# A change to a kernel

A Trainium2 kernel in Tile for eight cores. Each change is traced through the code before it is run; then its result is given, and at the end why.

## The inputs

From the reference program:

~~~python
kernel_name = 'mk_recurrent_d1_jaxref_r2_4894c2'
_drawn_inputs = setup_float32
def setup_float32(seed: int=0):
    np.random.seed(seed)
    _w = jnp.asarray
    def _L0_attn_setup():
        import jax, jax.numpy as jnp
        import numpy as np
        LN_EPS = 1e-05
        key = jax.random.key(0)
        ks = jax.random.split(key, 5)
        B, S, E, H = (4, 512, 512, 16)
        sd = E ** (-0.5)
        return {'x': jax.random.normal(ks[0], (B, S, E), jnp.float32), 'Wq': jax.random.normal(ks[1], (E, E), jnp.float32) * sd, 'Wk': jax.random.normal(ks[2], (E, E), jnp.float32) * sd, 'Wv': jax.random.normal(ks[3], (E, E), jnp.float32) * sd, 'bias_table': jax.random.normal(ks[4], (2 * S - 1, H), jnp.float32) * 0.02, 'ln_gamma': jnp.ones((E,), jnp.float32), 'ln_beta': jnp.zeros((E,), jnp.float32)}
    _L0_attn_in = _L0_attn_setup()
    def _L0_ffn_setup():
        import jax, jax.numpy as jnp
        import numpy as np
        import math
        BETA = 0.9
        THRESHOLD = 1.0
        NUM_STEPS = 5
        ALPHA = 2.0
        @jax.custom_vjp
        def spike_fn(u):
            return (u > 0).astype(u.dtype)
        def _spike_fwd(u):
            return (spike_fn(u), u)
        def _spike_bwd(u, g):
            s = jnp.pi / 2.0 * ALPHA * u
            return (g * (ALPHA / 2.0) / (1.0 + s * s),)
        spike_fn.defvjp(_spike_fwd, _spike_bwd)
        key = jax.random.key(0)
        k1, k2, k3 = jax.random.split(key, 3)
        n_embd = 512
        x = jax.random.normal(k1, (4, 1024, n_embd), dtype=jnp.float32)
        W_fc = jax.random.normal(k2, (4 * n_embd, n_embd), dtype=jnp.float32) / math.sqrt(n_embd)
        W_proj = jax.random.normal(k3, (n_embd, 4 * n_embd), dtype=jnp.float32) / math.sqrt(4 * n_embd)
        return {'x': x, 'W_fc': W_fc, 'W_proj': W_proj}
    _L0_ffn_in = _L0_ffn_setup()
    _d = {'L0_attn_x': _L0_attn_in['x'], 'L0_attn_Wq': _L0_attn_in['Wq'], 'L0_attn_Wk': _L0_attn_in['Wk'], 'L0_attn_Wv': _L0_attn_in['Wv'], 'L0_attn_bias_table': _L0_attn_in['bias_table'], 'L0_attn_ln_gamma': _L0_attn_in['ln_gamma'], 'L0_attn_ln_beta': _L0_attn_in['ln_beta'], 'L0_ffn_W_fc': _L0_ffn_in['W_fc'], 'L0_ffn_W_proj': _L0_ffn_in['W_proj']}
    _x0 = _d['L0_attn_x']
    _d['L0_attn_x'] = jax.random.normal(jax.random.fold_in(jax.random.key(0), 1), (8, 1024, 512), dtype=_x0.dtype)
    del _x0
    return _d
def setup_float32(seed=0):
    import zlib
    import numpy as np
    out = dict(_drawn_inputs(seed))
    spreads = {'L0_attn_ln_gamma': (1.0, 0.2), 'L0_attn_ln_beta': (0.0, 0.1)}
    factors = {'L0_attn_Wq': 6.036, 'L0_attn_Wk': 5.863}
    for name, (base, spread) in spreads.items():
        noise = np.random.default_rng([zlib.crc32(name.encode()), seed]).standard_normal(out[name].shape)
        drawn = base * np.exp(spread * noise) if base else spread * noise
        out[name] = jnp.asarray(drawn.astype(out[name].dtype))
    for name, factor in factors.items():
        out[name] = (out[name] * factor).astype(out[name].dtype)
    return out
def setup_inputs():
    return {k: jnp.asarray(v).astype(jnp.bfloat16) for k, v in setup_float32(0).items()}
~~~

## The kernel

This version passes the check below.

~~~python
import contextlib
import numpy as np
import concourse.bass as bass
import concourse.tile as tile
from concourse import mybir
from concourse.masks import make_identity
BF = mybir.dt.bfloat16
F32 = mybir.dt.float32
I32 = mybir.dt.int32
U16 = mybir.dt.uint16
AF = mybir.ActivationFunctionType
ALU = mybir.AluOpType
PSUM = bass.MemoryType.PSUM
DRAM = bass.MemoryType.DRAM
S, E, H, D, F = 1024, 512, 16, 32, 2048
NB, EK, FT = 8, 4, 16
SCALE = E ** -0.5
LN_EPS = 1e-5
SHIFT = 4.0
SUM_LO, SUM_HI = 1e-30, 1e30
XW = 1152
TABW = 1280
MESH = ("core_a", "core_b", "hbm")
def input_shard_spec():
    return {
        "L0_attn_x": (MESH, None, None),
        "L0_attn_Wq": (("core_a", "core_b"), "hbm"),
        "L0_attn_Wk": (("core_a", "core_b"), "hbm"),
        "L0_attn_Wv": (("core_a", "core_b"), "hbm"),
        "L0_ffn_W_fc": (MESH, None),
        "L0_ffn_W_proj": (None, MESH),
    }
def _spike_count(y):
    mem = np.float32(0.0)
    count = 0
    for _ in range(5):
        reset = np.float32(1.0) if mem - np.float32(1.0) > 0 else np.float32(0.0)
        mem = np.float32(np.float32(np.float32(0.9) * mem) + y) - reset
        count += int(mem - np.float32(1.0) > 0)
    return count
def _spike_thresholds():
    found = []
    for k in range(1, 6):
        lo, hi = np.float32(0.0), np.float32(2.0)
        while np.nextafter(lo, hi) < hi:
            mid = np.float32((lo + hi) / np.float32(2.0))
            if _spike_count(mid) >= k:
                hi = mid
            else:
                lo = mid
        found.append(float(lo))
    return found
def kernel(tc, ins, outs):
    nc = tc.nc
    out = outs[0]
    x_in = ins["L0_attn_x"]
    groups = [list(range(8))]
    thresholds = _spike_thresholds()
    levels = [(k / 5.0) / (1.0 + np.exp(-k / 5.0)) for k in range(1, 6)]
    with contextlib.ExitStack() as stack:
        pool = lambda name, bufs, **kw: stack.enter_context(tc.tile_pool(name=name, bufs=bufs, **kw))
        const = pool("const", 1)
        small = pool("small", 8)
        work = pool("work", 2)
        ppool = pool("p", 25)
        xtoep = pool("xtoep", 2)
        gat = pool("gat", 2)
        dram = pool("dram", 1, space=DRAM)
        sc_pool = pool("sc", 3, space=PSUM)
        misc_pool = pool("misc", 2, space=PSUM)
        def misc(shape, dt=F32):
            return misc_pool.tile(shape, dt, name="misc", tag="misc")
        x_sb = const.tile([128, NB, E], BF, name="x_sb")
        wsh = ppool.tile([128, 3, 256], BF, name="wsh", tag="p")
        for i, nm in enumerate("kqv"):
            nc.scalar.dma_start(out=wsh[:, i, :], in_=ins["L0_attn_W" + nm][:, :])
        for t in range(NB):
            nc.sync.dma_start(out=x_sb[:, t, :], in_=x_in[0, t * 128:(t + 1) * 128, :])
        tab = work.tile([128, 8, H], BF, name="tab", tag="tab", bufs=1)
        rows = 2 * 512 - 1
        nc.scalar.dma_start(out=tab[:, 0:7, :], in_=ins["L0_attn_bias_table"][0:896, :].rearrange("(a p) h -> p a h", p=128))
        nc.scalar.dma_start(out=tab[0:127, 7, :], in_=ins["L0_attn_bias_table"][896:rows, :])
        fsh = ppool.tile([128, 2, 512], BF, name="fsh", tag="p")
        nc.scalar.dma_start(out=fsh[:], in_=ins["L0_ffn_W_fc"][:, :].rearrange("(i p) c -> p i c", p=128))
        psh = ppool.tile([128, 4, 256], BF, name="psh", tag="p")
        nc.scalar.dma_start(out=psh[:], in_=ins["L0_ffn_W_proj"][:, :].rearrange("(a p) c -> p a c", p=128))
        gamma = const.tile([128, E], BF, name="gamma")
        beta = const.tile([128, E], BF, name="beta")
        for t, nm in ((gamma, "gamma"), (beta, "beta")):
            nc.scalar.dma_start(out=t[:], in_=ins["L0_attn_ln_" + nm][:].unsqueeze(0).broadcast_to([128, E]))
        ident = const.tile([128, 128], BF, name="ident")
        make_identity(nc, ident[:])
        flip = const.tile([128, 128], BF, name="flip")
        nc.vector.tensor_copy(flip[:], ident[:, ::-1])
        negone = const.tile([128, 128], BF, name="negone")
        nc.vector.memset(negone[:], -1.0)
        blk = const.tile([128, 128], BF, name="blk")
        nc.vector.memset(blk[:], 0.0)
        for j in range(4):
            nc.vector.memset(blk[32 * j:32 * j + 32, 32 * j:32 * j + 32], 1.0)
        nexpo = const.tile([128, 1], F32, name="nexpo")
        nc.gpsimd.memset(nexpo[:], -0.5)
        onecol = const.tile([128, 1], BF, name="onecol")
        nc.vector.memset(onecol[:], 1.0)
        def gather(dst, src):
            with tc.collective(replica_groups=groups, shared_outs=[dst[:]], sems=1) as cc:
                (recv,) = cc.sems
                inc = cc.remote_dma_broadcast_einops(dst[:], src, remote_sem=recv, repeat="R p f -> S p R f")
                cc.wait_inc(recv, inc, acquire=[dst[:]])
        wq_all = gat.tile([128, 8, 768], BF, name="wq_all", tag="big")
        wmine = ppool.tile([128, 3, 2, 128], BF, name="wmine", tag="p")
        ps = misc([128, 3, 2, 128], BF)
        for i in range(3):
            for j in range(2):
                nc.tensor.transpose(ps[:, i, j, :], wsh[:, i, j * 128:(j + 1) * 128], ident[:])
        nc.vector.tensor_copy(wmine[:], ps[:])
        gather(wq_all, wmine[:].rearrange("p i j c -> p (i j c)"))
        wview = wq_all[:].rearrange("p (a b) (i j c) -> p a b i j c", b=2, i=3, j=2)
        def wqkv(nm, g, e):
            return wview[:, g, e // 2, "kqv".index(nm), e % 2, :]
        xnT = const.tile([128, EK, S], BF, name="xnT")
        xnR = [ppool.tile([128, 2, 512], BF, name="xnR", tag="p") for _ in range(EK)]
        def norm_stats(src):
            st = small.tile([128, 6], F32, name="st", tag="st")
            nc.vector.bn_stats(st[:], src)
            mv = small.tile([128, 2], F32, name="mv", tag="mv")
            nc.vector.bn_aggr(mv[:], st[:])
            rstd = small.tile([128, 1], F32, name="rstd", tag="rstd")
            nc.gpsimd.tensor_scalar(rstd[:], mv[:, 1:2], LN_EPS, None, op0=ALU.add)
            nc.gpsimd.tensor_tensor(rstd[:], rstd[:], nexpo[:], op=ALU.pow)
            return mv, rstd
        for t in range(NB):
            mv, rstd = norm_stats(x_sb[:, t, :])
            xn = work.tile([128, E], BF, name="xn", tag="xn")
            nc.vector.tensor_scalar(xn[:], x_sb[:, t, :], mv[:, 0:1], rstd[:], op0=ALU.subtract, op1=ALU.mult)
            ps = sc_pool.tile([128, EK, 128], F32, name="xr", tag="sc")
            for e in range(EK):
                nc.tensor.matmul(ps[:, e, :], xn[:, e * 128:(e + 1) * 128], flip[:], start=e == 0, stop=e == EK - 1)
            for e in range(EK):
                nc.scalar.copy(xnR[e][:, t // 4, (t % 4) * 128:(t % 4 + 1) * 128], ps[:, e, :])
            ps = misc([128, EK, 128], BF)
            for e in range(EK):
                nc.tensor.transpose(ps[:, e, :], xn[:, e * 128:(e + 1) * 128], ident[:])
            nc.scalar.copy(xnT[:, :, t * 128:(t + 1) * 128], ps[:])
        kT = const.tile([128, 4, S], BF, name="kT")
        qT = const.tile([128, 4, S], BF, name="qT")
        kvar = const.tile([128, 4], F32, name="kvar")
        SH = {}
        def proj_k(g):
            for c in range(2):
                ps = misc([128, 512])
                for e in range(EK):
                    nc.tensor.matmul(ps[:], wqkv("k", g, e), xnR[e][:, c, :], start=e == 0, stop=e == EK - 1)
                nc.vector.tensor_copy(kT[:, g, c * 512:(c + 1) * 512], ps[:])
            junk = ppool.tile([128, S], BF, name="ksq", tag="p")
            ss = small.tile([128, 1], F32, name="ss", tag="ss")
            nc.scalar.activation(junk[:], kT[:, g, :], AF.Square, accum_out=ss[:])
            ssb = small.tile([128, 1], BF, name="ssb", tag="ssb")
            nc.vector.tensor_copy(ssb[:], ss[:])
            ps = misc([128, 1])
            nc.tensor.matmul(ps[:], blk[:], ssb[:], start=True, stop=True)
            nc.vector.tensor_scalar(kvar[:, g:g + 1], ps[:], SHIFT * SHIFT / (D * S), None, op0=ALU.mult)
        def proj_q(g, hf):
            cols = slice(hf * 512, hf * 512 + 512)
            ps = misc([128, 512])
            for e in range(EK):
                nc.tensor.matmul(ps[:], wqkv("q", g, e), xnT[:, e, cols], start=e == 0, stop=e == EK - 1)
            nc.vector.tensor_copy(qT[:, g, cols], ps[:])
            qsq = work.tile([128, 512], BF, name="qsq", tag="qsq", bufs=1)
            nc.vector.tensor_tensor(qsq[:], qT[:, g, cols], qT[:, g, cols], op=ALU.mult)
            ps2 = misc([128, 512])
            nc.tensor.matmul(ps2[:], blk[:], qsq[:], start=True, stop=True)
            sh = work.tile([128, 512], U16, name="shift", tag="shift", bufs=5)
            SH[(g, hf)] = sh[:].bitcast(BF)
            msq = work.tile([128, 512], BF, name="msq", tag="msq", bufs=1)
            nc.vector.tensor_scalar(msq[:], ps2[:], kvar[:, g:g + 1], None, op0=ALU.mult)
            half = work.tile([128, 512], U16, name="half", tag="half", bufs=1)
            nc.vector.tensor_scalar(half[:], msq[:].bitcast(U16), 1, None, op0=ALU.logical_shift_right)
            nc.vector.tensor_scalar(sh[:], half[:], float(0x1FBD), None, op0=ALU.add)
        V1 = const.tile([128, NB, H, 34], BF, name="V1")
        nc.gpsimd.memset(V1[:, :, :, 32:33], 1.0)
        def proj_v(tb):
            ps = misc([128, 512])
            for e in range(EK):
                nc.tensor.matmul(ps[:].rearrange("p (a c) -> p a c", a=4), xnR[e][:, tb // 4, (tb % 4) * 128:(tb % 4 + 1) * 128],
                                 wview[:, :, e // 2, 2, e % 2, :], start=e == 0, stop=e == EK - 1)
            nc.vector.tensor_copy(V1[:, tb, :, 0:32], ps[:].rearrange("p (h d) -> p h d", d=32))
        VP = []
        def prefix_v():
            Vp = gat.tile([128, NB - 1, E], BF, name="Vp", tag="big")
            VP.append(Vp)
            acc = ppool.tile([128, E], F32, name="vacc", tag="p")
            for i in range(7):
                v = V1[:, i, :, 0:32]
                av = acc[:].rearrange("p (h d) -> p h d", d=32)
                if i == 0:
                    nc.gpsimd.tensor_copy(av, v)
                else:
                    nc.gpsimd.tensor_tensor(av, av, v, op=ALU.add)
                nc.gpsimd.tensor_copy(Vp[:, i, :], acc[:])
        tabd = dram.tile([H, TABW], BF, name="tabd")
        def table():
            ps = misc([128, 8, 128], BF)
            for a in range(8):
                n = 128 if a < 7 else 127
                nc.tensor.transpose(ps[0:H, a, 0:n], tab[0:n, a, :], ident[0:n, 0:n])
            tabT = work.tile([H, TABW], BF, name="tabT", tag="tabT", bufs=1)
            flat = ps[0:H].rearrange("p a c -> p (a c)")
            nc.vector.tensor_copy(tabT[:, 0:rows], flat[:, 0:rows])
            nc.vector.tensor_copy(tabT[:, rows:TABW], flat[:, rows - 1:rows].broadcast_to([H, TABW - rows]))
            nc.sync.dma_start(out=tabd[:], in_=tabT[:])
        wfcT = const.tile([128, 8, EK * 256], BF, name="wfcT")
        wpT = const.tile([128, 8, 2 * E], BF, name="wpT")
        def share_fc():
            mine = ppool.tile([128, EK, 2, 128], BF, name="fmine", tag="p")
            for i in range(2):
                ps = misc([128, EK, 128], BF)
                for e in range(EK):
                    nc.tensor.transpose(ps[:, e, :], fsh[:, i, e * 128:(e + 1) * 128], ident[:])
                nc.vector.tensor_copy(mine[:, :, i, :], ps[:])
            gather(wfcT, mine[:].rearrange("p e i c -> p (e i c)"))
        def share_proj():
            mine = ppool.tile([128, 2, 4, 128], BF, name="pmine", tag="p")
            for i in range(2):
                ps = misc([128, 4, 128], BF)
                for a in range(4):
                    nc.tensor.transpose(ps[:, a, :], psh[:, a, i * 128:(i + 1) * 128], ident[:])
                nc.vector.tensor_copy(mine[:, i, :, :], ps[:])
            gather(wpT, mine[:].rearrange("p i a c -> p (i a c)"))
        o_bias = const.tile([128, NB, E], BF, name="o_bias")
        o_sb = const.tile([128, NB, E], BF, name="o_sb")
        def bias_pair(pr):
            ps = misc([128, NB, 2, 32])
            for jj in range(2):
                h = pr * 2 + jj
                xt = xtoep.tile([128, XW], BF, name="xt", tag="xt")
                src = bass.AP(tabd.tensor, tabd.offset + h * TABW, [[1, 128], [1, XW]])
                nc.sync.dma_start(out=xt[:], in_=src)
                for dd in range(0, -8, -1):
                    nb = NB + dd
                    nc.tensor.matmul(ps[:, 0:nb, jj, :], xt[:, (dd + 7) * 128:(dd + 8) * 128], V1[:, -dd:NB, h, 0:32],
                                     start=dd == 0, stop=False)
                nc.tensor.matmul(ps[:, 1:NB, jj, :], xt[:, 1024:1152], VP[0][:, :, h * 32:h * 32 + 32], start=False, stop=True)
            nc.vector.tensor_copy(o_bias[:, :, pr * 64:pr * 64 + 64], ps[:].rearrange("p s j d -> p s (j d)"))
        P = {}
        def burst(u, tb):
            hf, g = divmod(u, 4)
            pp = [ppool.tile([128, 2, 512], BF, name="p", tag="p") for _ in range(2)]
            P[(u, tb)] = pp
            sc = [sc_pool.tile([128, 2, 512], F32, name="sc", tag="sc") for _ in range(2)]
            for j in range(4):
                r = slice(32 * j, 32 * j + 32)
                nc.tensor.matmul(sc[j // 2][:, j % 2, :], kT[r, g, tb * 128:(tb + 1) * 128], qT[r, g, hf * 512:hf * 512 + 512],
                                 start=True, stop=False, tile_position=(32 * j, 0))
            for j in range(4):
                r = slice(32 * j, 32 * j + 1)
                nc.tensor.matmul(sc[j // 2][:, j % 2, :], negone[r, :], SH[(g, hf)][r, :],
                                 start=False, stop=True, tile_position=(32 * j, 0))
            for i in range(2):
                nc.scalar.activation(pp[i][:], sc[i][:], AF.Exp, scale=SCALE)
        rsum = const.tile([128, 2, H, 4], F32, name="rsum")
        def pv(u, i):
            hf, g = divmod(u, 4)
            ps = misc([128, 2, 4, 33])
            for jj in range(2):
                h = g * 4 + 2 * i + jj
                for sb in range(4):
                    for tb in range(NB):
                        nc.tensor.matmul(ps[:, jj, sb, :], P[(u, tb)][i][:, jj, sb * 128:(sb + 1) * 128], V1[:, tb, h, 0:33],
                                         start=tb == 0, stop=tb == NB - 1)
            h0 = g * 4 + 2 * i
            rs = rsum[:, hf, h0:h0 + 2, :]
            nc.vector.tensor_copy(rs, ps[:, :, :, 32])
            rcp = small.tile([128, 2, 4], F32, name="rcp", tag="rcp")
            nc.vector.reciprocal(rcp[:], rs)
            rb = rcp[:].unsqueeze(3).broadcast_to([128, 2, 4, 32])
            sl = (slice(None), slice(hf * 4, hf * 4 + 4), slice(h0 * 32, h0 * 32 + 64))
            ov = o_sb[sl].rearrange("p s (j d) -> p j s d", j=2)
            bv = o_bias[sl].rearrange("p s (j d) -> p j s d", j=2)
            tmp = work.tile([128, 2, 4, 32], F32, name="tmp", tag="tmp")
            nc.vector.tensor_tensor(tmp[:], ps[:, :, :, 0:32], rb, op=ALU.mult)
            nc.gpsimd.tensor_tensor(ov, bv, tmp[:], op=ALU.add)
        hT = {}
        def fc(hf, ft):
            if ft % 2 == 0:
                hT[(hf, ft // 2)] = ppool.tile([128, 2, 512], BF, name="hT", tag="p")
            ps = misc([128, 512])
            for e in range(EK):
                nc.tensor.matmul(ps[:], wfcT[:, ft // 2, e * 256 + (ft % 2) * 128:e * 256 + (ft % 2) * 128 + 128],
                                 xnT[:, e, hf * 512:hf * 512 + 512], start=e == 0, stop=e == EK - 1)
            u = work.tile([128, 512], BF, name="u", tag="u")
            nc.vector.tensor_scalar(u[:], ps[:], 0.0, None, op0=ALU.max)
            nc.gpsimd.tensor_tensor(hT[(hf, ft // 2)][:, ft % 2, :], u[:], u[:], op=ALU.mult)
        G = {}
        def proj(hf, tt):
            ps = misc([128, 512])
            for ft in range(FT):
                nc.tensor.matmul(ps[:], hT[(hf, ft // 2)][:, ft % 2, tt * 128:(tt + 1) * 128],
                                 wpT[:, ft // 2, (ft % 2) * E:(ft % 2 + 1) * E], start=ft == 0, stop=ft == FT - 1)
            y = ppool.tile([128, 512], F32, name="y", tag="p")
            nc.vector.tensor_copy(y[:], ps[:])
            gt = work.tile([128, E], BF, name="g", tag="g", bufs=4)
            G[hf * 4 + tt] = gt
            nc.vector.tensor_scalar(gt[:], y[:], thresholds[0], float(levels[0]), op0=ALU.is_gt, op1=ALU.mult)
            for k in range(1, 5):
                lv = work.tile([128, 512], BF, name="lv", tag="lv")
                nc.vector.tensor_scalar(lv[:], y[:], thresholds[k], float(levels[k]), op0=ALU.is_gt, op1=ALU.mult)
                nc.vector.tensor_tensor(gt[:], gt[:], lv[:], op=ALU.max)
        def normed(sb):
            mv, rstd = norm_stats(o_sb[:, sb, :])
            z = work.tile([128, E], BF, name="z", tag="z", bufs=3)
            nc.vector.tensor_scalar(z[:], o_sb[:, sb, :], mv[:, 0:1], rstd[:], op0=ALU.subtract, op1=ALU.mult)
            nc.vector.tensor_tensor(z[:], z[:], gamma[:], op=ALU.mult)
            nc.vector.tensor_tensor(z[:], z[:], beta[:], op=ALU.add)
            return z
        def finish(sb, z):
            fin = gat.tile([128, E], BF, name="fin", tag="fin")
            every = gat.tile([128, 8, E], BF, name="every", tag="big")
            nc.vector.tensor_tensor(z[:], z[:], G[sb][:], op=ALU.mult)
            nc.vector.tensor_tensor(fin[:], z[:], x_sb[:, sb, :], op=ALU.add)
            gather(every, fin[:])
            nc.sync.dma_start(out=out[:, sb * 128:(sb + 1) * 128, :].rearrange("r p e -> p r e"), in_=every[:])
        def check_sums():
            ok = work.tile([128, 128], F32, name="ok", tag="ok", bufs=1)
            rs = rsum[:].rearrange("p a h s -> p (a h s)")
            nc.vector.tensor_scalar(ok[:], rs, SUM_LO, None, op0=ALU.is_ge)
            nc.vector.scalar_tensor_tensor(ok[:], rs, SUM_HI, ok[:], op0=ALU.is_le, op1=ALU.mult)
            low = small.tile([128, 1], BF, name="low", tag="low", bufs=1)
            nc.vector.tensor_reduce(low[:], ok[:], axis=mybir.AxisListType.X, op=ALU.min)
            ps = misc([1, 1])
            nc.tensor.matmul(ps[:], low[:], onecol[:], start=True, stop=True)
            flag = small.tile([1, 1], I32, name="flag", tag="flag", bufs=1)
            nc.vector.tensor_copy(flag[:], ps[:])
            return flag
        def true_max_attention():
            with tc.For_i(0, NB, 1) as sb:
                qs = work.tile([128, 4, 128], BF, name="qs", tag="qsq", bufs=1)
                nc.vector.tensor_copy(qs[:], qT[:, :, bass.ds(sb * 128, 128)])
                slots = [ppool.tile([128, 2, 512], BF, name="slow_p", tag="p") for _ in range(4)]
                for h in range(H):
                    g, j = divmod(h, 4)
                    r = slice(32 * j, 32 * j + 32)
                    sc = sc_pool.tile([128, 2, 512], F32, name="sc", tag="sc")
                    for c in range(2):
                        nc.tensor.matmul(sc[:, c, :], qs[r, g, :], kT[r, g, c * 512:(c + 1) * 512],
                                         start=True, stop=True, tile_position=(32 * j, 0))
                    mx = small.tile([128, 1], F32, name="mx", tag="mx")
                    nc.vector.tensor_reduce(mx[:], sc[:].rearrange("p a c -> p (a c)"), axis=mybir.AxisListType.X, op=ALU.max)
                    nc.vector.tensor_scalar(mx[:], mx[:], -SCALE, None, op0=ALU.mult)
                    p, pT = slots[h % 2], slots[2 + h % 2]
                    nc.scalar.activation(p[:], sc[:], AF.Exp, scale=SCALE, bias=mx[:])
                    for c in range(2):
                        ps = misc([128, 4, 128], BF)
                        for i in range(4):
                            nc.tensor.transpose(ps[:, i, :], p[:, c, i * 128:(i + 1) * 128], ident[:])
                        nc.vector.tensor_copy(pT[:, c, :], ps[:].rearrange("p i c -> p (i c)"))
                    ps = misc([128, 33])
                    for tb in range(NB):
                        nc.tensor.matmul(ps[:], pT[:, tb // 4, (tb % 4) * 128:(tb % 4 + 1) * 128], V1[:, tb, h, 0:33],
                                         start=tb == 0, stop=tb == NB - 1)
                    rc = small.tile([128, 1], F32, name="rc", tag="rc")
                    nc.vector.reciprocal(rc[:], ps[:, 32:33])
                    sl = (slice(None), bass.ds(sb, 1), slice(h * 32, h * 32 + 32))
                    nc.vector.scalar_tensor_tensor(o_sb[sl].rearrange("p s d -> p (s d)"), ps[:, 0:32], rc[:],
                                                   o_bias[sl].rearrange("p s d -> p (s d)"), op0=ALU.mult, op1=ALU.add)
        proj_k(0)
        proj_q(0, 0)
        table()
        share_fc()
        share_proj()
        filler = []
        def add(cost, fn, *a, by=99):
            filler.append((cost, fn, a, by))
        for tb in range(NB):
            add(1.05, proj_v, tb, by=1)
        add(2.5, proj_k, 1, by=1)
        add(1.3, proj_q, 1, 0, by=1)
        add(0.0, prefix_v, by=1)
        add(1.8, bias_pair, 0, by=1)
        add(1.8, bias_pair, 1, by=1)
        for g in range(2, 4):
            add(2.5, proj_k, g, by=g)
            add(1.3, proj_q, g, 0, by=g)
            add(1.8, bias_pair, 2 * g - 2, by=g)
            add(1.8, bias_pair, 2 * g - 1, by=g)
        add(1.3, proj_q, 0, 1, by=4)
        add(1.8, bias_pair, 6, by=4)
        add(1.8, bias_pair, 7, by=4)
        for g in range(1, 4):
            add(1.3, proj_q, g, 1, by=4 + g)
            for ft in range(g * 4 - 4, g * 4):
                add(1.05, fc, 0, ft)
        for ft in range(12, 16):
            add(1.05, fc, 0, ft)
        total = sum(f[0] for f in filler)
        credit = 0.0
        def emit(i=0):
            nonlocal credit
            c, fn, a, by = filler.pop(i)
            credit -= c
            fn(*a)
        for u in range(8):
            while any(f[3] <= u for f in filler):
                emit(next(i for i, f in enumerate(filler) if f[3] <= u))
            for tb in range(NB):
                burst(u, tb)
                if u > 0 and tb in (0, 1):
                    pv(u - 1, tb)
                credit += total / 64.0
                while filler and credit >= filler[0][0]:
                    emit()
        pv(7, 0)
        pv(7, 1)
        while filler:
            emit()
        flag = check_sums()
        proj(0, 0)
        good = nc.values_load(flag[0:1, 0:1], min_val=0, max_val=128)
        with tc.If(good < 128):
            true_max_attention()
        z = normed(0)
        for sb in range(NB):
            if sb:
                z = normed(sb)
                if sb == 4:
                    for ft in range(FT):
                        fc(1, ft)
                proj(sb // 4, sb % 4)
            finish(sb, z)
~~~

## The check

Each version is built for the chip and then run in the instruction-level simulator with its race detector on. The run must end, and the outputs must be finite and agree with the reference within bounds. A version can fail by a data race, a semaphore race, a deadlock, NaN or inf, wrong values, a read of memory that it has not written, or a refusal by the build. The simulator fills memory that was never written with NaN and refuses most reads of bytes that still belong to an earlier tile. Tile gives a tile its slot at its first write; tiles of one tag take their slots in the order in which the code first writes them, while other ready work may be reordered; a deadlock over slots is found when the kernel is built.

## Change 1, to the kernel above

~~~diff
--- before.py
+++ after.py
@@ -62,7 +62,7 @@
         const = pool("const", 1)
         small = pool("small", 8)
         work = pool("work", 2)
-        ppool = pool("p", 25)
+        ppool = pool("p", 26)
         xtoep = pool("xtoep", 2)
         gat = pool("gat", 2)
         dram = pool("dram", 1, space=DRAM)
@@ -93,7 +93,7 @@
         flip = const.tile([128, 128], BF, name="flip")
         nc.vector.tensor_copy(flip[:], ident[:, ::-1])
         negone = const.tile([128, 128], BF, name="negone")
-        nc.vector.memset(negone[:], -1.0)
+        nc.vector.memset(negone[:], -1.0 / D)
         blk = const.tile([128, 128], BF, name="blk")
         nc.vector.memset(blk[:], 0.0)
         for j in range(4):
@@ -147,6 +147,7 @@
         kvar = const.tile([128, 4], F32, name="kvar")
         SH = {}
         def proj_k(g):
+            yield 2.1
             for c in range(2):
                 ps = misc([128, 512])
                 for e in range(EK):
@@ -154,20 +155,23 @@
                 nc.vector.tensor_copy(kT[:, g, c * 512:(c + 1) * 512], ps[:])
             junk = ppool.tile([128, S], BF, name="ksq", tag="p")
             ss = small.tile([128, 1], F32, name="ss", tag="ss")
-            nc.scalar.activation(junk[:], kT[:, g, :], AF.Square, accum_out=ss[:])
+            nc.vector.scalar_tensor_tensor(junk[:], kT[:, g, :], 1.0, kT[:, g, :], op0=ALU.mult, op1=ALU.mult, accum_out=ss[:])
             ssb = small.tile([128, 1], BF, name="ssb", tag="ssb")
             nc.vector.tensor_copy(ssb[:], ss[:])
+            yield 0.1
             ps = misc([128, 1])
             nc.tensor.matmul(ps[:], blk[:], ssb[:], start=True, stop=True)
             nc.vector.tensor_scalar(kvar[:, g:g + 1], ps[:], SHIFT * SHIFT / (D * S), None, op0=ALU.mult)
         def proj_q(g, hf):
+            yield 1.05
             cols = slice(hf * 512, hf * 512 + 512)
             ps = misc([128, 512])
             for e in range(EK):
                 nc.tensor.matmul(ps[:], wqkv("q", g, e), xnT[:, e, cols], start=e == 0, stop=e == EK - 1)
             nc.vector.tensor_copy(qT[:, g, cols], ps[:])
-            qsq = work.tile([128, 512], BF, name="qsq", tag="qsq", bufs=1)
+            qsq = work.tile([128, 512], BF, name="qsq", tag="qsq")
             nc.vector.tensor_tensor(qsq[:], qT[:, g, cols], qT[:, g, cols], op=ALU.mult)
+            yield 0.27
             ps2 = misc([128, 512])
             nc.tensor.matmul(ps2[:], blk[:], qsq[:], start=True, stop=True)
             sh = work.tile([128, 512], U16, name="shift", tag="shift", bufs=5)
@@ -180,6 +184,7 @@
         V1 = const.tile([128, NB, H, 34], BF, name="V1")
         nc.gpsimd.memset(V1[:, :, :, 32:33], 1.0)
         def proj_v(tb):
+            yield 1.05
             ps = misc([128, 512])
             for e in range(EK):
                 nc.tensor.matmul(ps[:].rearrange("p (a c) -> p a c", a=4), xnR[e][:, tb // 4, (tb % 4) * 128:(tb % 4 + 1) * 128],
@@ -187,6 +192,7 @@
             nc.vector.tensor_copy(V1[:, tb, :, 0:32], ps[:].rearrange("p (h d) -> p h d", d=32))
         VP = []
         def prefix_v():
+            yield 0.0
             Vp = gat.tile([128, NB - 1, E], BF, name="Vp", tag="big")
             VP.append(Vp)
             acc = ppool.tile([128, E], F32, name="vacc", tag="p")
@@ -229,19 +235,30 @@
             gather(wpT, mine[:].rearrange("p i a c -> p (i a c)"))
         o_bias = const.tile([128, NB, E], BF, name="o_bias")
         o_sb = const.tile([128, NB, E], BF, name="o_sb")
+        started = set()
+        def half_heads(t, pr, hf):
+            return t[:, hf * 4:hf * 4 + 4, pr * 64:pr * 64 + 64]
         def bias_pair(pr):
-            ps = misc([128, NB, 2, 32])
+            ps = None
             for jj in range(2):
                 h = pr * 2 + jj
                 xt = xtoep.tile([128, XW], BF, name="xt", tag="xt")
                 src = bass.AP(tabd.tensor, tabd.offset + h * TABW, [[1, 128], [1, XW]])
                 nc.sync.dma_start(out=xt[:], in_=src)
+                yield 0.9
+                if jj == 0:
+                    ps = misc([128, NB, 2, 32])
                 for dd in range(0, -8, -1):
                     nb = NB + dd
                     nc.tensor.matmul(ps[:, 0:nb, jj, :], xt[:, (dd + 7) * 128:(dd + 8) * 128], V1[:, -dd:NB, h, 0:32],
                                      start=dd == 0, stop=False)
                 nc.tensor.matmul(ps[:, 1:NB, jj, :], xt[:, 1024:1152], VP[0][:, :, h * 32:h * 32 + 32], start=False, stop=True)
             nc.vector.tensor_copy(o_bias[:, :, pr * 64:pr * 64 + 64], ps[:].rearrange("p s j d -> p s (j d)"))
+            started.add(pr)
+            for hf in range(2):
+                if (pr, hf) in started:
+                    ov = half_heads(o_sb, pr, hf)
+                    nc.gpsimd.tensor_tensor(ov, ov, half_heads(o_bias, pr, hf), op=ALU.add)
         P = {}
         def burst(u, tb):
             hf, g = divmod(u, 4)
@@ -253,7 +270,7 @@
                 nc.tensor.matmul(sc[j // 2][:, j % 2, :], kT[r, g, tb * 128:(tb + 1) * 128], qT[r, g, hf * 512:hf * 512 + 512],
                                  start=True, stop=False, tile_position=(32 * j, 0))
             for j in range(4):
-                r = slice(32 * j, 32 * j + 1)
+                r = slice(32 * j, 32 * j + 32)
                 nc.tensor.matmul(sc[j // 2][:, j % 2, :], negone[r, :], SH[(g, hf)][r, :],
                                  start=False, stop=True, tile_position=(32 * j, 0))
             for i in range(2):
@@ -261,27 +278,33 @@
         rsum = const.tile([128, 2, H, 4], F32, name="rsum")
         def pv(u, i):
             hf, g = divmod(u, 4)
-            ps = misc([128, 2, 4, 33])
+            pr = g * 2 + i
+            ps = None
             for jj in range(2):
-                h = g * 4 + 2 * i + jj
+                yield 0.85
+                if jj == 0:
+                    ps = misc([128, 2, 4, 33])
                 for sb in range(4):
                     for tb in range(NB):
-                        nc.tensor.matmul(ps[:, jj, sb, :], P[(u, tb)][i][:, jj, sb * 128:(sb + 1) * 128], V1[:, tb, h, 0:33],
+                        nc.tensor.matmul(ps[:, jj, sb, :], P[(u, tb)][i][:, jj, sb * 128:(sb + 1) * 128], V1[:, tb, 2 * pr + jj, 0:33],
                                          start=tb == 0, stop=tb == NB - 1)
-            h0 = g * 4 + 2 * i
-            rs = rsum[:, hf, h0:h0 + 2, :]
+            rs = rsum[:, hf, 2 * pr:2 * pr + 2, :]
             nc.vector.tensor_copy(rs, ps[:, :, :, 32])
             rcp = small.tile([128, 2, 4], F32, name="rcp", tag="rcp")
             nc.vector.reciprocal(rcp[:], rs)
             rb = rcp[:].unsqueeze(3).broadcast_to([128, 2, 4, 32])
-            sl = (slice(None), slice(hf * 4, hf * 4 + 4), slice(h0 * 32, h0 * 32 + 64))
-            ov = o_sb[sl].rearrange("p s (j d) -> p j s d", j=2)
-            bv = o_bias[sl].rearrange("p s (j d) -> p j s d", j=2)
-            tmp = work.tile([128, 2, 4, 32], F32, name="tmp", tag="tmp")
-            nc.vector.tensor_tensor(tmp[:], ps[:, :, :, 0:32], rb, op=ALU.mult)
-            nc.gpsimd.tensor_tensor(ov, bv, tmp[:], op=ALU.add)
+            ov = half_heads(o_sb, pr, hf).rearrange("p s (j d) -> p j s d", j=2)
+            if pr in started:
+                bv = half_heads(o_bias, pr, hf).rearrange("p s (j d) -> p j s d", j=2)
+                tmp = work.tile([128, 2, 4, 32], F32, name="tmp", tag="tmp")
+                nc.vector.tensor_tensor(tmp[:], ps[:, :, :, 0:32], rb, op=ALU.mult)
+                nc.gpsimd.tensor_tensor(ov, bv, tmp[:], op=ALU.add)
+            else:
+                nc.vector.tensor_tensor(ov, ps[:, :, :, 0:32], rb, op=ALU.mult)
+            started.add((pr, hf))
         hT = {}
-        def fc(hf, ft):
+        def fc(hf, ft, late=False):
+            yield 1.05
             if ft % 2 == 0:
                 hT[(hf, ft // 2)] = ppool.tile([128, 2, 512], BF, name="hT", tag="p")
             ps = misc([128, 512])
@@ -289,8 +312,14 @@
                 nc.tensor.matmul(ps[:], wfcT[:, ft // 2, e * 256 + (ft % 2) * 128:e * 256 + (ft % 2) * 128 + 128],
                                  xnT[:, e, hf * 512:hf * 512 + 512], start=e == 0, stop=e == EK - 1)
             u = work.tile([128, 512], BF, name="u", tag="u")
-            nc.vector.tensor_scalar(u[:], ps[:], 0.0, None, op0=ALU.max)
-            nc.gpsimd.tensor_tensor(hT[(hf, ft // 2)][:, ft % 2, :], u[:], u[:], op=ALU.mult)
+            dst = hT[(hf, ft // 2)][:, ft % 2, :]
+            if late:
+                nc.scalar.activation(u[:], ps[:], AF.Relu)
+                eng = nc.vector if ft % 2 else nc.gpsimd
+                eng.tensor_tensor(dst, u[:], u[:], op=ALU.mult)
+            else:
+                nc.vector.tensor_scalar(u[:], ps[:], 0.0, None, op0=ALU.max)
+                nc.gpsimd.tensor_tensor(dst, u[:], u[:], op=ALU.mult)
         G = {}
         def proj(hf, tt):
             ps = misc([128, 512])
@@ -298,7 +327,7 @@
                 nc.tensor.matmul(ps[:], hT[(hf, ft // 2)][:, ft % 2, tt * 128:(tt + 1) * 128],
                                  wpT[:, ft // 2, (ft % 2) * E:(ft % 2 + 1) * E], start=ft == 0, stop=ft == FT - 1)
             y = ppool.tile([128, 512], F32, name="y", tag="p")
-            nc.vector.tensor_copy(y[:], ps[:])
+            nc.scalar.copy(y[:], ps[:])
             gt = work.tile([128, E], BF, name="g", tag="g", bufs=4)
             G[hf * 4 + tt] = gt
             nc.vector.tensor_scalar(gt[:], y[:], thresholds[0], float(levels[0]), op0=ALU.is_gt, op1=ALU.mult)
@@ -334,7 +363,7 @@
             return flag
         def true_max_attention():
             with tc.For_i(0, NB, 1) as sb:
-                qs = work.tile([128, 4, 128], BF, name="qs", tag="qsq", bufs=1)
+                qs = work.tile([128, 4, 128], BF, name="qs", tag="qsq")
                 nc.vector.tensor_copy(qs[:], qT[:, :, bass.ds(sb * 128, 128)])
                 slots = [ppool.tile([128, 2, 512], BF, name="slow_p", tag="p") for _ in range(4)]
                 for h in range(H):
@@ -363,58 +392,71 @@
                     sl = (slice(None), bass.ds(sb, 1), slice(h * 32, h * 32 + 32))
                     nc.vector.scalar_tensor_tensor(o_sb[sl].rearrange("p s d -> p (s d)"), ps[:, 0:32], rc[:],
                                                    o_bias[sl].rearrange("p s d -> p (s d)"), op0=ALU.mult, op1=ALU.add)
-        proj_k(0)
-        proj_q(0, 0)
+        from collections import deque
+        def run(gen):
+            for _ in gen:
+                pass
+        class Filler:
+            def __init__(self):
+                self.items = deque()
+                self.cost = None
+                self.gen = None
+            def add(self, gen, front=False):
+                (self.items.appendleft if front else self.items.append)(gen)
+            def spend(self, credit):
+                while True:
+                    if self.gen is None:
+                        if not self.items:
+                            return 0.0
+                        self.gen = self.items.popleft()
+                        self.cost = next(self.gen, None)
+                    if self.cost is not None and credit < self.cost * 0.6:
+                        return credit
+                    if self.cost is not None:
+                        credit -= self.cost
+                        self.cost = next(self.gen, None)
+                    if self.cost is None:
+                        self.gen = None
+        def weave(*gens):
+            live = list(gens)
+            pending = [next(g, None) for g in live]
+            while any(p is not None for p in pending):
+                for i, g in enumerate(live):
+                    if pending[i] is not None:
+                        yield pending[i]
+                        pending[i] = next(g, None)
         table()
         share_fc()
         share_proj()
-        filler = []
-        def add(cost, fn, *a, by=99):
-            filler.append((cost, fn, a, by))
-        for tb in range(NB):
-            add(1.05, proj_v, tb, by=1)
-        add(2.5, proj_k, 1, by=1)
-        add(1.3, proj_q, 1, 0, by=1)
-        add(0.0, prefix_v, by=1)
-        add(1.8, bias_pair, 0, by=1)
-        add(1.8, bias_pair, 1, by=1)
-        for g in range(2, 4):
-            add(2.5, proj_k, g, by=g)
-            add(1.3, proj_q, g, 0, by=g)
-            add(1.8, bias_pair, 2 * g - 2, by=g)
-            add(1.8, bias_pair, 2 * g - 1, by=g)
-        add(1.3, proj_q, 0, 1, by=4)
-        add(1.8, bias_pair, 6, by=4)
-        add(1.8, bias_pair, 7, by=4)
-        for g in range(1, 4):
-            add(1.3, proj_q, g, 1, by=4 + g)
-            for ft in range(g * 4 - 4, g * 4):
-                add(1.05, fc, 0, ft)
-        for ft in range(12, 16):
-            add(1.05, fc, 0, ft)
-        total = sum(f[0] for f in filler)
+        order = tc.manual_schedule(engines={mybir.EngineType.PE})
+        order.__enter__()
+        run(weave(proj_k(0), proj_q(0, 0), proj_v(0), proj_v(1), proj_v(2)))
+        fill = Filler()
+        for tb in range(3, NB):
+            fill.add(proj_v(tb))
+        fill.add(weave(proj_k(1), proj_q(1, 0)))
+        fill.add(prefix_v())
+        fill.add(weave(proj_k(2), proj_q(2, 0)))
+        fill.add(weave(proj_k(3), proj_q(3, 0), fc(0, 0), fc(0, 1)))
+        fill.add(weave(bias_pair(0), fc(0, 2), bias_pair(1), fc(0, 3)))
+        for g in range(4):
+            fill.add(weave(proj_q(g, 1), bias_pair(2 + g), fc(0, 4 + 2 * g), fc(0, 5 + 2 * g)))
+        fill.add(weave(bias_pair(6), fc(0, 12), fc(0, 13)))
+        fill.add(weave(bias_pair(7), fc(0, 14), fc(0, 15)))
         credit = 0.0
-        def emit(i=0):
-            nonlocal credit
-            c, fn, a, by = filler.pop(i)
-            credit -= c
-            fn(*a)
         for u in range(8):
-            while any(f[3] <= u for f in filler):
-                emit(next(i for i, f in enumerate(filler) if f[3] <= u))
             for tb in range(NB):
                 burst(u, tb)
-                if u > 0 and tb in (0, 1):
-                    pv(u - 1, tb)
-                credit += total / 64.0
-                while filler and credit >= filler[0][0]:
-                    emit()
-        pv(7, 0)
-        pv(7, 1)
-        while filler:
-            emit()
+                if u > 0 and tb == 1:
+                    fill.add(pv(u - 1, 1), front=True)
+                    fill.add(pv(u - 1, 0), front=True)
+                credit = fill.spend(credit + 1.3)
+        fill.spend(1e9)
+        run(pv(7, 0))
+        run(pv(7, 1))
         flag = check_sums()
         proj(0, 0)
+        order.__exit__(None, None, None)
         good = nc.values_load(flag[0:1, 0:1], min_val=0, max_val=128)
         with tc.If(good < 128):
             true_max_attention()
@@ -424,6 +466,6 @@
                 z = normed(sb)
                 if sb == 4:
                     for ft in range(FT):
-                        fc(1, ft)
+                        run(fc(1, ft, late=True))
                 proj(sb // 4, sb % 4)
             finish(sb, z)
~~~

### Trace

**Step 1. Hunks in order.**
- `ppool` goes from 25 to 26 slots of 2 KiB.
- `negone` becomes -1/32.
- `proj_k`, `proj_q`, `proj_v`, `prefix_v`, `bias_pair`, `pv` and `fc` become generators. Each `yield` is a cost and a place where other work is inserted.
- The sum of squares in `proj_k` moves from ScalarE to VectorE with `accum_out`.
- Tag `qsq` goes to two slots, in `proj_q` and in `true_max_attention`.
- `bias_pair` and `pv` take `ps` from tag `misc` after a yield and keep it over a later one. `started` picks which of the two adds the bias to `o_sb`.
- `burst` uses 32 rows of `negone` and `SH` instead of one.
- `fc` gains `late`; `proj` copies `y` on ScalarE.
- `filler` is replaced by `Filler` and `weave`, and TensorE is put under `tc.manual_schedule(engines={mybir.EngineType.PE})`.

**Step 2. Space.** Bytes per partition:
- `const`: 94304 (x_sb, xnT, kT, qT, o_bias, o_sb at 8192 each; wfcT and wpT 16384 each; V1 8704; gamma and beta 2048; four 256-byte squares; rsum 512; small columns 96).
- `work`: 27904 with `qsq` at 2048.
- `p`: 26 × 2048 = 53248.
- `xtoep`: 4608.
- `gat`: 24576 + 2048.
- `small`: about 2112.

The sum is 208800 against about 208 KiB, so it fits with about 4,000 bytes left. PSUM is 3 × 2 banks for `sc` plus 2 for `misc`, which is all eight; `misc` can have no third bank.

**Step 3. The shift.** Does the 32-row product still subtract the same number? `blk` sums over each 32-row block, so `ps2` is equal on the 32 rows of a head, and `kvar` likewise. Thus `SH` is the same on those rows. The sum 32 × (-1/32) × shift equals -shift, and 1/32 is exact in bf16. The row tile stays (32j, 0), with 32 partitions in it, and the values agree.

**Step 4. The new VectorE sum.** `scalar_tensor_tensor(junk, kT, 1.0, kT, mult, mult, accum_out=ss)` reads two SBUF inputs that start in the same quadrant, so the different-quadrant hazard is absent. `ss` is F32. How this form folds its accumulator is not printed, and the Trainium skill does not say it for this builder call; a small doubt remains about the shift's size.

**Step 5. Does each burst find its `SH`?** Credit grows 1.3 per burst, 10.4 per `u`. `proj_v(3..7)` costs 5.25 and the first k/q weave 3.52, so 8.77 is spent by the end of u=0, and `SH[(1, 0)]` exists. By the end of u=1, 20.8 is available against 15.69 through `proj_q(2, 0)`. By the end of u=2, 31.2 against 21.31 through group 3. `proj_q(0, 1)` ends at about 39.03, with 41.6 available at the end of u=3. `proj_q(1, 1)`, at about 47.65, is inside 52. The names are bound in time, in emission order.

**Step 6. Tag `p`.** By u=7 all eight `hT` tiles may be live, with 16 tiles of u=6 and 2 from `burst(7, 0)`: 26. `burst(7, 1)` asks for two more before `pv(6, ...)` is emitted. Is that a cycle? Only its ScalarE exponentials wait. Its TensorE matmuls write `sc`, whose slots are freed by the exponentials of `burst(7, 0)`, so TensorE reaches `pv(6, 0)` and releases the old tiles. No cycle arises there.

**Step 7. Tag `misc` in the weaves.** The pool is `misc_pool = pool("misc", 2, space=PSUM)`. In the ordinary weave of `proj_q`, one `bias_pair` and two `fc`, the bias tile holds one slot over a yield and the others take turns on the second, each ending its use before its next yield. That weave moves on.

The other one is `weave(bias_pair(0), fc(0, 2), bias_pair(1), fc(0, 3))`. Run by hand:
- Start: `pending` advances each generator to its first yield. The biases issue their first `xt` loads; no `misc` tile is written.
- i=0: `bias_pair(0)` reaches `if jj == 0: ps = misc([128, NB, 2, 32])`, writes its jj=0 matmuls, issues the second `xt` load and stops at the second `yield 0.9`. Its `ps` is slot A, unread.
- i=1: `fc(0, 2)` takes slot B, and ends; the VectorE maximum frees B.
- i=2: `bias_pair(1)` takes B for its jj=0 matmuls and stops at its second yield. B is held.
- i=3: `fc(0, 3)` writes `ps = misc([128, 512])`, a third live tile.

**Step 8. Can A or B be freed before that?** A is released after `nc.vector.tensor_copy(o_bias[...], ps[:]...)`, which stands after the jj loop and needs the jj=1 matmuls. `bias_pair(0)` emits these in the second round of the weave, after the matmuls of `fc(0, 3)`. The same holds for B and `bias_pair(1)`. The VectorE copies cannot move ahead of matmuls they depend on.

Could TensorE run the jj=1 matmuls first? Under a free scheduler it could, since those matmuls need no new `misc` slot. But `order.__enter__()` precedes the weaves and names TensorE, and `order.__exit__` comes after `proj(0, 0)`. The body of `manual_schedule` is not printed; its name and use hold TensorE to the written order. So `fc(0, 3)`'s first matmul waits for A or B, and the jj=1 matmuls stand behind it on the same engine. Bursts placed in between touch only `sc` and free no `misc` slot.

**Step 9. The split of the weave across bursts.** `spend` may stop between the yields, but it keeps `self.gen` until that generator ends, so a `pv` put at the front cannot enter. The order of the four members is fixed whatever the credit is. The cycle does not depend on timing.

**Step 10. Remaining places.** `xt` has two slots, first written in the order bias 0, bias 1, bias 0, bias 1; each third write waits only for an earlier half's matmuls. A bias pair adds to `o_sb` only where `(pr, hf)` has started; otherwise `pv` adds the bias, so each half gets it once. GpSimd operands there are in SBUF. In `fc` with `late`, ScalarE reads PSUM and GpSimd or VectorE reads `u` from SBUF, which is legal.

**Step 11. Weighing.** The fault met first is the slot cycle: two bias accumulators hold both `misc` banks while `fc(0, 3)` asks for a third ahead of the matmuls that would release one. It is certain if TensorE keeps the written order, and is expected when the kernel is built. The accumulator doubt of Step 4 would come only in a run. The forecast is a deadlock.

Verdict before the run: it deadlocks (chance of passing: 6 in 100).

### Result

The version deadlocked.

~~~text
concourse.bass_interp.DeadlockException: Deadlock detected!
Tile every_3643 (needed by I-3646, InstRemoteDMABroadcastHostgenTriggerAnt from kernel.py::106) is waiting for a slot of tag 'big' of pool 'gat' (bufs=2); all of that tag's slots are held by Vp_653, wq_all_163.
Tile xt_1339 (needed by I-1340, InstDMACopy from kernel.py::247) is waiting for a slot of tag 'xt' (without tag= or offset=, a tile's tag is its name) of pool 'xtoep' (bufs=2); all of that tag's slots are held by xt_1050, xt_1099.
Tile misc_1115 (needed by I-1116, InstMatmult from kernel.py::312) is waiting for a slot of tag 'misc' (without tag= or offset=, a tile's tag is its name) of pool 'misc' (bufs=2); all of that tag's slots are held by misc_1040, misc_1089.
If the tiles on a line above must be live at the same time, raise bufs= for their tag or give some of them another tag.
Core 0, ins I-1117, InstMatmult from kernel.py::312 deadlocked waiting for instruction I-1116, InstMatmult from kernel.py::312 to start in instruction I-1117
Core 0, ins I-1118, InstMatmult from kernel.py::312 deadlocked waiting for instruction I-1117, InstMatmult from kernel.py::312 to start in instruction I-1118
Core 0, ins I-1121, InstTensorScalarPtr from kernel.py::321 deadlocked waiting for instruction I-1119, InstMatmult from kernel.py::312 to complete in instruction I-1121
Core 0, ins I-1122, InstTensorTensor from kernel.py::322 deadlocked waiting for instruction I-1121, InstTensorScalarPtr from kernel.py::321 to complete in instruction I-1122
Core 0, ins I-1123, InstMatmult from kernel.py::253 deadlocked waiting for instruction I-1119, InstMatmult from kernel.py::312 to start in instruction I-1123
Core 0, ins I-1124, InstMatmult from kernel.py::253 deadlocked waiting for instruction I-1123, InstMatmult from kernel.py::253 to start in instruction I-1124
Core 0, ins I-1125, InstMatmult from kernel.py::253 deadlocked waiting for instruction I-1123, InstMatmult from kernel.py::253 to start in instruction I-1125
[cut]
~~~

## Trying a fix

Steps 7 and 8 found it: misc_1040 and misc_1089 are the accumulators of bias_pair(0) and bias_pair(1), and misc_1115 is that of fc(0, 3). The xt_1339 and every_3643 lines follow from it. A weave must hold one bias pair only.

~~~diff
--- before.py
+++ after.py
@@ -402,5 +402,11 @@
                 self.cost = None
                 self.gen = None
+            def resume(self, cost, gen):
+                yield cost
+                yield from gen
             def add(self, gen, front=False):
+                if front and self.gen is not None:
+                    self.items.appendleft(self.resume(self.cost, self.gen))
+                    self.gen = None
                 (self.items.appendleft if front else self.items.append)(gen)
             def spend(self, credit):
@@ -439,5 +445,6 @@
         fill.add(weave(proj_k(2), proj_q(2, 0)))
         fill.add(weave(proj_k(3), proj_q(3, 0), fc(0, 0), fc(0, 1)))
-        fill.add(weave(bias_pair(0), fc(0, 2), bias_pair(1), fc(0, 3)))
+        fill.add(weave(bias_pair(0), fc(0, 2)))
+        fill.add(weave(bias_pair(1), fc(0, 3)))
         for g in range(4):
             fill.add(weave(proj_q(g, 1), bias_pair(2 + g), fc(0, 4 + 2 * g), fc(0, 5 + 2 * g)))
@@ -448,5 +455,5 @@
             for tb in range(NB):
                 burst(u, tb)
-                if u > 0 and tb == 1:
+                if u > 0 and tb == 0:
                     fill.add(pv(u - 1, 1), front=True)
                     fill.add(pv(u - 1, 0), front=True)
~~~

Each weave now holds one misc bank over a yield. The split alone would meet tag p: at u=5, sixteen old tiles, six hT and the new bursts pass 26 before pv(4, 0), which waits behind a weave. Here pv suspends that weave, taking the second bank, and ends its first half by burst(u, 1), needing at most 16 + 1 + 8 = 25 tiles. The folding of accum_out stays the main doubt. Chance of passing: 77 in 100.

The patched version passed the check.

The pass confirms that the `misc` cycle is gone; on a chip the patched version was not run. The patch cures the fault. It gives up interleaving `bias_pair(0)` with `bias_pair(1)`, and `pv` is now added one burst earlier and interrupts an open weave. The `p` cycle that the forecast counts rests on recounting, since no run tested the `resume` hunk or the `tb == 0` line alone. The weaves left hold at most one bias pair each; those without a bias pair keep no `misc` bank over a yield, so "Each weave now holds one misc bank" above means at most one.

## Why change 1 failed

The rule, from `pool("misc", 2, space=PSUM)` and the written order that `manual_schedule` keeps on TensorE: an accumulator kept over a yield holds its slot while other members of the weave ask for one, so with two slots a weave may hold only one such tile while another member still asks for a new one ahead of the matmuls that would release it. Before the change `bias_pair` and `pv` were plain functions that used up their `ps` before returning.

The recount gives tag `p` a rule too: `pv(u - 1, 0)` frees eight of the sixteen old tiles, so it has to be written before a burst whose `sc` tile needs a slot still held for an exponential that has no `p` slot. Otherwise a burst's `sc` tile waits for exponentials that wait for `p` slots, and the releasing matmuls stand behind that burst on TensorE. Before the change `pv(u - 1, 0)` ran whole right after `burst(u, 0)`. Suspending the open weave restores a prompt `pv`; that weave holds at most one `misc` slot, so `pv` has the other.

On a chip. The build stops while the instructions are being ordered, so no program exists and nothing reaches a chip.

The trace in hindsight. The forecast of the trace was right, by the right cause: Steps 7 and 8 decided it. Step 8 rested on the unseen body of `manual_schedule`; the message line in which I-1123 waits for I-1119 to start confirms its reading.

Step 5 has wrong counts. "15.69 through `proj_q(2, 0)`" should be 12.29; "`proj_q(0, 1)` ends at about 39.03" should be 34.73; "`proj_q(1, 1)`, at about 47.65" should be 43.35. In each case a `pv` placed at the front still waits for the open weave, so its 3.4 comes later; the last two figures also count the closing 0.9 of `bias_pair`, which stands after `proj_q` in its weave. Its conclusion stands.

Step 6 is wrong that no cycle arises. `spend` empties its queue in u=6 and returns 0.0, so after `burst(7, 1)` the credit of 1.3 pays only for the jj=0 half of `pv(6, 0)`: 0.45 is left and 0.51 is needed. `burst(7, 2)` is written next, and its second `sc` tile needs a slot of `burst(7, 1)`, whose exponentials wait for `p` slots that the jj=1 half behind it would free.

By the same count the failing version, with its `misc` cycle set aside, would already stop in u=2. The weave with two bias pairs delays `pv(1, 0)` until after `burst(2, 5)`. To pass that burst TensorE needs 16 tiles of u=1, nine new ones and two `hT`, 27 against 26. With the weave only split, u=2 fits and the stop comes in u=5, as the forecast of the try says. The printed part of the message does not show this cycle, since the `misc` stop comes first.

The accumulator doubt of Step 4 is in a line that the patched version keeps, and that version passed.

To carry over. When generators are interleaved under a fixed engine order, count for each pool tag the tiles held over a yield, and check that the next member's new tile still has a slot before the instructions that would free one.
